# A change to a kernel

A Trainium2 kernel in raw Bass. Each change is traced through the code before it is run; then its result is given, and at the end why.

## The inputs

From the reference program:

~~~python
kernel_name = 'mk_gps_d1_gnn_r16_8e442d'
~~~

The reference program's inputs, by name, type and shape:

~~~text
x: float32 [3125, 256]
src: int32 [50000]
dst: int32 [50000]
edge_type_3: int32 [50000]
L0_gnn_conv_w: float32 [3, 3, 256, 256]
L0_gnn_gru_wih: float32 [3, 768, 256]
L0_gnn_gru_whh: float32 [3, 768, 256]
L0_gnn_gru_bih: float32 [3, 768]
L0_gnn_gru_bhh: float32 [3, 768]
L0_gnn_ln_gamma: float32 [256]
L0_gnn_ln_beta: float32 [256]
L0_mix_Wqkv: float32 [768, 256]
L0_mix_bqkv: float32 [768]
L0_mix_Wproj: float32 [256, 256]
L0_mix_bproj: float32 [256]
L0_mix_temperature: float32 [1, 8, 1, 1]
L0_ffn_Wg: float32 [256, 8]
L0_ffn_bg: float32 [8]
L0_ffn_W1: float32 [8, 256, 1024]
L0_ffn_b1: float32 [8, 1024]
L0_ffn_W2: float32 [8, 1024, 256]
L0_ffn_b2: float32 [8, 256]
~~~

## The kernel

This version passes the check below. Parts that the changes do not touch are left out, as marked.

~~~python
import concourse.bass as bass
from concourse import mybir
from contextlib import ExitStack
import math
F32 = mybir.dt.float32
F16 = mybir.dt.float16
BF16 = mybir.dt.bfloat16
I16 = mybir.dt.int16
I32 = mybir.dt.int32
ALU = mybir.AluOpType
ACT = mybir.ActivationFunctionType
AX = mybir.AxisListType
N, C, E = 3125, 256, 50000
STEPS, TYPES = 3, 3
P = 128
KC = C // P
PT = 112
TILES = 28
NP = PT * TILES
GW = 4 * PT
GROUPS = NP // GW
LAST = N - PT * (TILES - 1)
DT = 48
NKEY = TYPES * DT
TYPEKEY = 0.25
NODST = 4000
EROWS = E // P
EREST = E - EROWS * P
EB = 4
NCH = EB * P
BATCH = 2
NB = (EROWS + BATCH) // BATCH
MB = NB - 1
FIRST = NCH - NB * BATCH
SLABS = 12
NU = TYPES * KC
SIZES = (2 * PT,) + (GW,) * (GROUPS - 1) + (2 * PT,)
GPU = 6
LEAD, LANDS, ARRIVES, COUNTS, GATES, SLACK = 17.0, 2.5, 2.5, 0.56, 1.56, 8.0
BANKS, KEPT, SURE = 3, 3, 1
NULL = 8192.0
MOST = (N - 1) // DT + 1
HEADS, HD = 8, 32
ND = HD // 2 + 1
QUAD = P // HD
PLACES = ND + 1
PIECES = ((0, 5), (5, 9), (9, 13), (13, ND))
VD = HD + 1
# ... lines 49 to 55 stand in the diff
SPARE = NP
def diagonal(j):
    return j % PLACES if j % PLACES == ND else ND - 1 - j % PLACES
def counted(eng, sem, base):
    count = [0]
    def step(ins):
        count[0] += 1
        ins.then_inc(sem, 1)
        eng.wait_ge(sem, base + count[0])
        return count[0]
    return step
def scoped(nc, ctx):
    mine = []
    def sem(name):
        mine.append(nc.alloc_semaphore(name))
        return mine[-1]
    def give_back():
        nc.clear_and_free_semaphores(mine)
        nc.all_engine_barrier()
    ctx.callback(give_back)
    return sem
def gps_layer_kernel(nc, A):
    def sb(name, shape, dt=F32):
        return nc.alloc_sbuf_tensor(name, shape, dt)
    sem = nc.alloc_semaphore
    out = A["out"]
    table0 = nc.dram_tensor("xn_rows", [NP, 2 * C], F16).ap()
    tables = [table0] + [nc.dram_tensor(f"h_rows{s}", [TYPES * NP, 2 * C], F16).ap() for s in (1, 2)]
    hT0 = nc.dram_tensor("xn_cols", [P, KC, NP], F32).ap()
    hTs = [nc.dram_tensor(f"h_cols{s}", [TYPES, P, KC, NP], F32).ap() for s in (1, 2)]
    xf = nc.dram_tensor("xf_rows", [NP, C], F32).ap()
    acc_rows = nc.dram_tensor("acc_rows", [NP + P, C], F32).ap()
    ident = sb("ident", [P, P])
    ones = sb("ones", [1, 512])
    keys = sb("keys", [P, NB * BATCH])
    bases = sb("bases", [1, NB], I32)
    idx0 = sb("idx0", [P, NCH], I32)
    idx1 = sb("idx1", [P, NCH], I32)
    tab = sb("tab", [1, 2], I32)
    main_at = sb("main_at", [1, NB], I32)
    shift = sb("shift", [P, 1])
    iota_keys = sb("iota_keys", [P, NKEY], F16)
    s_z = sem("const_zeroed")
    s_c = sem("const_ready")
    cdve = sem("const_dve")
    iota_d = sb("iota_d", [P, DT], I32)
    with nc.Block() as block:
        @block.gpsimd
        def _(e):
            e.memset(ident[:, :], 0.0).then_inc(s_z, 1)
            e.wait_ge(s_z, 1)
            e.affine_select(out=ident[:, :], in_=ident[:, :], compare_op=ALU.not_equal, fill=1.0,
# ... lines 108 to 117 left out
    landed = [nc.alloc_semaphore(f"g_landed{r}") for r in range(SLABS)]
    with nc.sbuf_tensor("xnT", [P, KC, NP], F32) as xnT:
        ring = xnT[:, :, :].rearrange("p k n -> p (k n)").bitcast(F16)[:, 0:SLABS * BATCH * 2 * C].rearrange("p (r b c) -> p r b c", r=SLABS, b=BATCH)
        with nc.sbuf_tensor("acc_mix", [PT, TILES, C], F32) as acc:
            mix(nc, A, acc, xnT, ident, ones, acc_rows, edges, table0, hT0, ring, landed)
        gnn(nc, A, tables, [hT0] + hTs, idx0, idx1, keys, bases, main_at, shift, tab, iota_keys, ident, acc_rows, xf, ring, landed)
    ffn(nc, A, acc_rows, ident, ones, xf, out)
def mix(nc, A, acc, xnT, ident, ones, acc_rows, edges, rows_to, cols_to, ring, landed):
    q_cols = nc.dram_tensor("q_cols", [KC, P + P // 2, NP], F32).ap()
    with ExitStack() as ctx:
        def sb(name, shape, dt=F32):
            return ctx.enter_context(nc.sbuf_tensor(f"mix_{name}", shape, dt))
# ... lines 130 to 133 left out
        mix_moments(nc, A, acc, xnT, ident, ones, q_cols, K, edges, rows_to, cols_to)
        mix_answers(nc, A, acc, q_cols, K, acc_rows, edges["idx0"], rows_to, ring, landed)
def turned_queries(q_cols, u, a, b):
    q = q_cols[u % KC]
    return bass.AP(q.tensor, q.offset + 4 * a * NP + u // KC * GW, [[NP, P], [4 * NP, b - a], [1, GW]])
# ... lines 139 to 141 left out
def mix_moments(nc, A, acc, xnT, ident, ones, q_cols, K, edges, rows_to, cols_to):
    with ExitStack() as ctx:
        sem = scoped(nc, ctx)
        def sb(name, shape, dt=F32):
            return ctx.enter_context(nc.sbuf_tensor(f"mk_{name}", shape, dt))
        def ps(name, shape):
            return ctx.enter_context(nc.psum_tensor(f"mk_{name}", shape, F32))
# ... lines 149 to 187 left out
        ei = room[:, 0:3 * EB * P].bitcast(I32).rearrange("p (k b q) -> p k b q", k=3, b=EB)
# ... lines 189 to 196 left out
        most_i = line[:, 1232:1233].bitcast(I32)
# ... lines 198 to 200 left out
        S = {n: sem(f"mk_{n}") for n in ("in", "w_in", "bq2", "zero", "mask", "wq", "set", "biased", "bq_in", "bq_sum", "bq", "q_sum", "q_out", "q_norm", "q_root", "q_dve", "q_spread", "q_new",
                                         "kv", "sq", "v", "ss", "root", "small", "ext", "wrap", "linear", "feat", "mm", "sums", "turned", "factor", "out")}
        n_z, n_x, n_t, n_c, n_o, n_g, n_l, n_b, n_v, n_s, n_r = (sem(f"norm_{n}") for n in (
            "zeroed", "rows", "turned", "copied", "stored", "high", "low", "stats", "var", "std", "inverse"))
        x_in = [sem(f"norm_x_in{g}") for g in range(GROUPS)]
        row_stored = [sem(f"norm_row_stored{b}") for b in range(2)]
        e_set, e_in, e_io, e_d, e_row, e_t, e_lim, e_pl, e_low, e_pb = (sem(f"edge_{n}") for n in (
            "set", "loaded", "iota", "dve", "rows", "turned", "limits", "limits_turned", "lows", "lows_spread"))
        e_flag, e_pf = sem("edge_flag"), sem("edge_flag_spread")
# ... lines 210 to 213 left out
        q_stored = [sem(f"mk_q_stored{b}") for b in range(2)]
        r_in = [sem(f"mk_r_in{p}") for p in range(len(PIECES))]
# ... lines 216 to 224 left out
        def dve_edges(e):
# ... lines 226 to 264 left out
            e.sem_inc(e_flag, 1)
# ... lines 266 to 333 left out
        def pe_turn(e, j):
# ... lines 335 to 337 left out
            for t in range(2):
                for k in range(KC):
                    mm = e.transpose(ptt[:, t, k, :], xr[(2 * j + t) % 4][:, k * P:(k + 1) * P], ident[0:PT, 0:PT])
            mm.then_inc(n_t, 1)
        with nc.Block() as block:
            @block.sync
            def _(e):
# ... lines 345 to 347 left out
                load_edges(e, 0, "src")
# ... lines 349 to 383 left out
            def _(e):
# ... lines 385 to 409 left out
                def spread(g):
# ... lines 411 to 413 left out
                    for m in range(KC):
                        for t in range(4):
                            mm = e.matmul(pkv[m][:, t * PT:(t + 1) * PT], qx[:, t * KC + m, :, :].rearrange("p i h -> p (i h)"), ident[0:PT, 0:PT], start=True, stop=True)
                        mm.then_inc(S["q_spread"], 1)
                e.wait_ge(S["bq_in"], 1)
                e.matmul(pm[4][:, 0:KC], bq2i[:, :], ident[0:KC, 0:KC], start=True, stop=True).then_inc(S["bq_sum"], 1)
# ... lines 420 to 565 left out
            def _(e):
# ... lines 567 to 571 left out
                step(e.tensor_reduce(same_head[:, :], ident[:, :].rearrange("p (i h) -> p h i", h=QUAD), AX.X, ALU.add))
                e.sem_inc(S["set"], 1)
# ... lines 574 to 582 left out
                def biases():
# ... lines 584 to 589 left out
                    step(e.tensor_scalar(three[:, :], part[0][:, :], ident[0:3, 0:1], None, ALU.mult))
                    step(e.scalar_tensor_tensor(out=three[:, :], in0=part[1][:, :], scalar=ident[0:3, 1:2], in1=three[:, :], op0=ALU.mult, op1=ALU.add))
                    step(e.scalar_tensor_tensor(out=bias3[:, :], in0=part[2][:, :], scalar=ident[0:3, 2:3], in1=three[:, :], op0=ALU.mult, op1=ALU.add))
                    e.sem_inc(S["biased"], 1)
                def factors():
# ... lines 595 to 603 left out
                    for r in (0, 64):
                        step(e.tensor_copy(unit[r:r + VD, :], ident[r:r + VD, r:r + VD]))
                        step(e.tensor_copy(spread_e[r:r + VD, :, :].rearrange("p (a q) e -> p a q e", q=2)[:, :, r // 64, :], ident[r:r + VD, r + 1:r + VD].unsqueeze(1).to_broadcast([VD, 2, HD])))
                    step(e.tensor_copy(K["window"][:, 0:P // 2], ident[:, P // 2:P]))
                    step(e.tensor_copy(K["window"][:, P // 2:P + P // 2], ident[:, :]))
# ... lines 609 to 641 left out
                def features(i, h):
# ... lines 643 to 646 left out
                    turned = bass.AP(x[0:n, :, :].tensor, x[0:n, h:h + 1, :].offset, [list(a[0]), [E, 2], [1, ND], [1, HD]])
# ... lines 648 to 714 left out
def mix_answers(nc, A, acc, q_cols, K, acc_rows, idx0, rows_from, ring, landed):
    with ExitStack() as ctx:
        sem = scoped(nc, ctx)
        def sb(name, shape, dt=F32):
            return ctx.enter_context(nc.sbuf_tensor(f"ma_{name}", shape, dt))
        def ps(name, shape):
            return ctx.enter_context(nc.psum_tensor(f"ma_{name}", shape, F32))
        UNITS = GROUPS * KC
        RING = 3
        W, M = K["W"], K["M"]
        R = [K["R0"]] + [sb(f"R{i}", [P, ND, GW]) for i in range(1, RING)]
# ... lines 726 to 732 left out
        py = [ps(f"py{b}", [P, GW]) for b in range(2)]
        pz, pden = ps("pz", [P, GW]), ps("pden", [P, GW])
        po = [ps(f"po{b}", [PT, 2, C]) for b in range(2)]
        S = {n: sem(f"ma_{n}") for n in ("in", "T", "same", "small", "feat", "square", "z", "G", "den", "den_out", "inv", "y", "final", "po", "added", "parked")}
        r_in = [[sem(f"ma_r_in{i}{p}") for p in range(len(PIECES))] for i in range(RING)]
        with nc.Block() as block:
            @block.sync
            def _(e):
                def park(g):
                    e.wait_ge(S["added"], 2 * g + 2)
                    e.dma_start(acc_rows[g * GW:(g + 1) * GW, :].rearrange("(i p) c -> p i c", p=PT), acc[:, 4 * g:4 * g + 4, :]).then_inc(S["parked"], 16)
# ... lines 744 to 759 left out
            def _(e):
                for b in range(SLABS):
                    for c in range(BATCH):
                        o = FIRST + (b + 1) * BATCH + c
                        e.indirect_dma_start(ring[:, b, c, :], None, rows_from, bass.IndirectOffsetOnAxis(ap=idx0[:, o:o + 1], axis=0)).then_inc(landed[b], 16)
# ... lines 765 to 767 left out
            def _(e):
                def project(g):
                    e.wait_ge(S["in"], 16)
                    e.wait_ge(S["final"], KC * (g + 1))
                    for b in range(2):
                        if g:
                            e.wait_ge(S["added"], 2 * (g - 1) + b + 1)
# ... lines 775 to 830 left out
            def _(e):
                step = counted(e, S["small"], 0)
                e.tensor_copy(all_same[:, :, :], K["same_head"][:, :].unsqueeze(2).to_broadcast([P, QUAD, HD])).then_inc(S["same"], 1)
                def table(m):
                    x = K["window"][:, :]
                    near = bass.AP(x.tensor, x.offset, [list(x.ap[0]), [1, P], [4, ND]])
# ... lines 837 to 842 left out
                def add(g):
                    for b in range(2):
                        e.wait_ge(S["po"], 2 * g + b + 1)
                        r = acc[:, 4 * g + 2 * b:4 * g + 2 * b + 2, :]
                        e.tensor_tensor(r, r, po[b][:, :, :], ALU.add).then_inc(S["added"], 1)
# ... lines 848 to 912 left out
def gnn(nc, A, tables, cols, idx0, idx1, keys, bases, main_at, shift, tab, iota_keys, ident, acc_rows, xf, ring, landed):
    with ExitStack() as ctx:
        sem = scoped(nc, ctx)
        def sb(name, shape, dt=F32):
            return ctx.enter_context(nc.sbuf_tensor(f"g_{name}", shape, dt))
        def ps(name, shape):
            return ctx.enter_context(nc.psum_tensor(f"g_{name}", shape, F32))
# ... lines 920 to 927 left out
        pre_at = sb("pre_at", [1, NB], I32)
        pre_now = sb("pre_now", [1, 1], I32)
        pre_idx = sb("pre_idx", [P, BATCH], I32)
# ... lines 931 to 945 left out
        S = {n: sem(f"g_{n}") for n in ("w_in", "b_in", "set", "onehot", "batch", "added", "cleared", "pr", "pz", "pi", "ph", "r", "z", "t1", "t2", "n", "d",
                                        "dz", "hnew", "turn", "rows_hi", "rows_lo", "hsum", "zero", "scales", "moments", "spread", "levelled", "outer", "final", "rank", "product", "weights")}
        h_in = [sem(f"g_h_in{i}") for i in range(2)]
        w_type = [sem(f"g_w_type{t}") for t in range(TYPES)]
        row_store = [sem(f"g_row_store{i}") for i in range(2)]
        base_in = [sem(f"g_base_in{i}") for i in range(2)]
        parked_in = [sem(f"g_parked_in{i}") for i in range(2)]
        out_store = [sem(f"g_out_store{i}") for i in range(2)]
        col_store = [sem(f"g_col_store{t}") for t in range(TYPES)]
        V = [{n: sem(f"g{s}_pre_{n}") for n in ("idx", "paced", "onehot", "batch", "added", "now", "seen", "set", "done")} for s in range(STEPS)]
        pre_landed = [nc.alloc_semaphore(f"g{s}_pre_landed") for s in range(STEPS)]
# ... lines 957 to 1002 left out
        def pe_products(e, s, t):
            wi, wm = raw(t)
            e.wait_ge(w_type[t], 32 * (s + 1))
            for j, (bank, free) in enumerate(((pr, "r"), (ph, "t1"), (pi, "t2"), (pz, "z"))):
# ... lines 1007 to 1011 left out
                for k in range(KC):
                    mm = e.matmul(bank[:, 0:384], wm[:, k, m * P:(m + 1) * P], wi[:, k, half * 384:(half + 1) * 384], start=(k == 0), stop=(k == KC - 1))
                mm.then_inc(S["product"], 1)
        def act_products(e, s):
            for t in range(TYPES):
                for j, bank in enumerate((pr, ph, pi, pz)):
                    e.wait_ge(S["product"], 4 * (TYPES * s + t) + j + 1)
                    e.activation(wc[:, t, j // 2, j % 2 * 384:(j % 2 + 1) * 384], bank[:, 0:384], ACT.Copy).then_inc(S["weights"], 1)
# ... lines 1020 to 1029 left out
        def pe_range(e, s, first, end):
            for b in range(first, end):
                e.wait_ge(S["onehot"], s * MB + b + 1)
                if b >= BANKS:
                    e.wait_ge(S["added"], s * MB + b - BANKS + 1)
                e.wait_ge(landed[b % SLABS], landings(s, b))
                count_batch(e, pagg[b % BANKS], ring[:, b % SLABS, :, :], onehot[:, b % 4, :, :], S["batch"])
        def pe_unit(e, s, v):
            q = s * UNITS + v
            _, g, t, m = place(q)
            G, W = s * NG + g, width(g)
            for i, (p, gate, part, first, final, done, free) in enumerate((
# ... lines 1042 to 1049 left out
                if v % NU == 0 and i == 1:
                    e.wait_ge(S["added"], s * MB + batches_needed(g))
# ... lines 1052 to 1059 left out
        def pe_turn(e, s, v):
# ... lines 1061 to 1064 left out
            src = base_of(g) if last(s) else hn[:, t, :, :]
# ... lines 1066 to 1078 left out
            for c in range(2):
                for k in range(KC):
                    mm = e.transpose(ptr[:, c, k * P:(k + 1) * P], src[:, k, (2 * b + c) * PT:(2 * b + c + 1) * PT], ident[:, :])
            mm.then_inc(S["turn"], 1)
        def act_clear(e, s, g):
            if s:
                e.wait_ge(S["added"], s * MB)
# ... lines 1086 to 1089 left out
        def act_unit(e, s, v):
            q = s * UNITS + v
            _, g, t, m = place(q)
            W = width(g)
# ... lines 1094 to 1115 left out
        def dve_pre(e, s):
# ... lines 1117 to 1120 left out
            idx = idx1 if s else idx0
            with e.Fori(0, rounds) as r:
                with e.Fori(0, number) as b:
                    e.tensor_copy(pre_idx[:, :], idx[:, bass.ds(b * BATCH + FIRST, BATCH)]).then_inc(V[s]["idx"], 1)
                    e.scalar_tensor_tensor(out=onehot[:, 0, :, :], in0=iota_keys[:, :].unsqueeze(1).to_broadcast([P, BATCH, NKEY]), scalar=pre_shift[:, 0:1],
                                           in1=keys[:, bass.ds(b * BATCH, BATCH)].unsqueeze(2).to_broadcast([P, BATCH, NKEY]), op0=ALU.add, op1=ALU.is_equal).then_inc(V[s]["onehot"], 1)
                    e.tensor_copy(pre_now[:, :], pre_at[0:1, bass.ds(b, 1)]).then_inc(V[s]["now"], 1)
                    e.wait_ge(V[s]["now"], r * NB + b + 1)
                    e.sem_inc(V[s]["seen"], 1)
# ... lines 1130 to 1132 left out
                    e.tensor_tensor(agg[:, :, bass.ds(o, DT)], agg[:, :, bass.ds(o, DT)], pagg[0][:, :, :], ALU.add).then_inc(V[s]["added"], 1)
                    e.wait_ge(V[s]["added"], r * NB + b + 1)
# ... lines 1135 to 1137 left out
            e.sem_inc(V[s]["done"], 1)
        def dve_add(e, s, b):
            o = e.value_load(main_at[0:1, b + 1:b + 2], min_val=0, max_val=NP)
            e.wait_ge(S["batch"], s * MB + b + 1)
            if b:
                e.wait_ge(S["added"], s * MB + b)
            e.tensor_tensor(agg[:, :, bass.ds(o, DT)], agg[:, :, bass.ds(o, DT)], pagg[b % BANKS][:, :, :], ALU.add).then_inc(S["added"], 1)
# ... lines 1145 to 1216 left out
        def dve_reset_gate(e, s, v):
            q = s * UNITS + v
            _, g, t, m = place(q)
            W = width(g)
# ... lines 1221 to 1225 left out
        def dve_candidate(e, s, v):
            q = s * UNITS + v
            W = width(place(q)[1])
# ... lines 1229 to 1231 left out
        def dve_difference(e, s, v):
            q = s * UNITS + v
            _, g, t, m = place(q)
            G, W = s * NG + g, width(g)
# ... lines 1236 to 1239 left out
        def dve_weigh(e, s, v):
            q = s * UNITS + v
            W = width(place(q)[1])
# ... lines 1243 to 1245 left out
        def dve_new(e, s, v):
            q = s * UNITS + v
            _, g, t, m = place(q)
            G, W = s * NG + g, width(g)
# ... lines 1250 to 1257 left out
            if last(s):
# ... lines 1259 to 1263 left out
                total = base_of(g)[:, m, 0:W]
                e.tensor_tensor(total, total, new, ALU.add).then_inc(S["hsum"], 1)
        with nc.Block() as block:
            @block.gpsimd
            def _(e):
                rounds, number = pre_rounds(e)
                for s in range(STEPS):
# ... lines 1271 to 1273 left out
                    with e.Fori(0, rounds) as r:
                        with e.Fori(0, number) as b:
                            e.wait_ge(V[s]["idx"], r * NB + b + 1)
                            e.sem_inc(V[s]["paced"], 1)
                            for c in range(BATCH):
                                e.indirect_dma_start(pre_ring[:, c, :], None, tables[s], bass.IndirectOffsetOnAxis(ap=pre_idx[:, c:c + 1], axis=0)).then_inc(pre_landed[s], 16)
                    idx = idx1 if s else idx0
                    for b in range(0 if s else SLABS, MB):
                        if s * MB + b >= SLABS:
                            e.wait_ge(S["batch"], s * MB + b - SLABS + 1)
                        for c in range(BATCH):
                            o = FIRST + (b + 1) * BATCH + c
                            e.indirect_dma_start(ring[:, b % SLABS, c, :], None, tables[s], bass.IndirectOffsetOnAxis(ap=idx[:, o:o + 1], axis=0)).then_inc(landed[b % SLABS], 16)
            @block.sync
            def _(e):
                def load_states(G):
# ... lines 1290 to 1295 left out
                    for t in range(TYPES):
                        src = cols[s][t] if s else cols[0]
                        if s:
                            e.wait_ge(col_store[t], 16 * ((s - 1) * NG + g + 1))
                        e.dma_start(hT[G % 2][:, t, :, 0:width(g)], src[:, :, node_at(g):node_at(g) + width(g)]).then_inc(h_in[G % 2], 16)
# ... lines 1301 to 1337 left out
                for v in range(UNITS + 6):
# ... lines 1339 to 1352 left out
                    for o, (g, b, u) in enumerate(ENDS):
                        a = node_at(g) + 2 * b * PT
                        if u == v:
                            if o >= 2:
                                e.wait_ge(out_store[o % 2], 32 * (o // 2))
                            e.dma_start(parked[:, 2 * (o % 2):2 * (o % 2) + 2, :], acc_rows[a:a + 2 * PT, :].rearrange("(a p) c -> p a c", p=PT)).then_inc(parked_in[o % 2], 16)
                        if u + 5 == v:
                            e.wait_ge(S["outer"], o + 1)
                            e.dma_start(acc_rows[a:a + 2 * PT, :].rearrange("(a p) c -> p a c", p=PT), levels[:, 2 * (o % 2):2 * (o % 2) + 2, :]).then_inc(out_store[o % 2], 16)
                            e.wait_ge(S["final"], o + 1)
                            e.dma_start(xf[a:a + 2 * PT, :].rearrange("(a p) c -> p a c", p=PT), parked[:, 2 * (o % 2):2 * (o % 2) + 2, :]).then_inc(out_store[o % 2], 16)
# ... lines 1364 to 1425 left out
                        if 0 < v <= UNITS:
                            dve_new(e, s, v - 1)
                        if v < UNITS:
                            dve_reset_gate(e, s, v)
                            dve_batches(e, s, GPU * v + 5)
                            dve_batches(e, s, GPU * v + 6)
                            dve_candidate(e, s, v)
                        if last(s):
                            dve_scale(e, v, step)
                            dve_moments(e, v, step)
def ffn(nc, A, acc_rows, ident, ones, xf, out):
    with ExitStack() as ctx:
        sem = scoped(nc, ctx)
        def sb(name, shape, dt=F32):
            return ctx.enter_context(nc.sbuf_tensor(f"f_{name}", shape, dt))
        rows = sb("rows", [PT, TILES, C])
        xT = [sb(f"xT{i}", [P, KC, PT]) for i in range(2)]
        wg, bg = sb("wg", [P, KC, XPT]), sb("bg", [PT, XPT])
        none = sb("none", [P, C])
        io_i, io = sb("io_i", [PT, P], I32), sb("io", [PT, P])
        id_i, ids = sb("id_i", [PT, TILES], I32), sb("ids", [PT, TILES])
        before, column = sb("before", [PT, PT]), sb("column", [PT, 1])
        lg, at_top = sb("lg", [PT, TILES, XPT]), sb("at_top", [PT, TILES, XPT])
        top, ew = sb("top", [PT, 2, TILES]), sb("ew", [PT, TILES])
        chosen, weight = sb("chosen", [PT, 2, TILES]), sb("weight", [PT, 2, TILES])
        low, high = sb("low", [PT, TILES]), sb("high", [PT, TILES])
        side, held = sb("side", [PT, 2, TILES]), sb("held", [PT, 2, TILES])
        taken = sb("taken", [PT, TILES, XPT])
        mine = [sb(f"mine{k}", [PT, TILES, XPT]) for k in range(2)]
        run = [sb(f"run{i}", [1, TPAD + TILES, XPT]) for i in range(2)]
        full_i, full = sb("full_i", [1, XPT], I32), [sb(f"full{i}", [1, XPAD + XPT]) for i in range(2)]
        first_tile = sb("first_tile", [1, XPT + 2], I32)
# ... lines 1458 to 1492 stand in the diff
            t1 = e.value_load(first_tile[0:1, x + 1:x + 2], min_val=1, max_val=NFT)
# ... lines 1494 to 1501 stand in the diff
            for k in range(KC):
                mm = e.matmul(pl[:, i, :], xT[i % 2][:, k, :], wg[:, k, :], start=(k == 0), stop=(k == KC - 1))
            mm.then_inc(S["logits"], 1)
        def dve_choose(e, step):
            e.wait_ge(S["made"], 6)
            step(e.tensor_copy(io[:, :], io_i[:, :]))
            step(e.tensor_scalar(ids[:, :], id_i[:, :], -float(SPARE), None, ALU.add))
            iob = io[:, 0:XPT].unsqueeze(1).to_broadcast([PT, TILES, XPT])
            e.wait_ge(S["gate_in"], 32)
            e.wait_ge(S["logits"], TILES)
            step(e.tensor_tensor(lg[:, :, :], pl, bg[:, :].unsqueeze(1).to_broadcast([PT, TILES, XPT]), ALU.add))
            for k in range(2):
                step(e.tensor_reduce(top[:, k, :], lg[:, :, :], AX.X, ALU.max))
                step(e.tensor_tensor(at_top[:, :, :], lg[:, :, :], top[:, k, :].unsqueeze(2).to_broadcast([PT, TILES, XPT]), ALU.is_equal))
                step(e.scalar_tensor_tensor(out=at_top[:, :, :], in0=iob, scalar=-float(XPT), in1=at_top[:, :, :], op0=ALU.add, op1=ALU.mult))
                step(e.tensor_reduce(ew[:, :], at_top[:, :, :], AX.X, ALU.min))
                step(e.tensor_scalar(chosen[:, k, :], ew[:, :], float(XPT), None, ALU.add))
                if k == 0:
                    step(e.tensor_tensor(mine[0][:, :, :], iob, chosen[:, 0, :].unsqueeze(2).to_broadcast([PT, TILES, XPT]), ALU.is_equal))
                    step(e.scalar_tensor_tensor(out=lg[:, :, :], in0=mine[0][:, :, :], scalar=-3.0e38, in1=lg[:, :, :], op0=ALU.mult, op1=ALU.add))
            e.tensor_tensor(top[:, 1, :], top[:, 1, :], top[:, 0, :], ALU.subtract).then_inc(S["gap"], 1)
            step(e.tensor_tensor(low[:, :], chosen[:, 0, :], chosen[:, 1, :], ALU.min))
            step(e.tensor_tensor(high[:, :], chosen[:, 0, :], chosen[:, 1, :], ALU.max))
            for k, c in enumerate((low, high)):
                step(e.tensor_tensor(mine[k][:, :, :], iob, c[:, :].unsqueeze(2).to_broadcast([PT, TILES, XPT]), ALU.is_equal))
            e.tensor_tensor(taken[:, :, :], mine[0][:, :, :], mine[1][:, :, :], ALU.add).then_inc(S["taken"], 1)
        def dve_weights(e, step):
            e.wait_ge(S["exp"], 1)
            step(e.tensor_scalar(top[:, 0, :], ew[:, :], 1.0, None, ALU.add))
            step(e.reciprocal(held[:, 0, :], top[:, 0, :]))
            step(e.tensor_tensor(held[:, 1, :], ew[:, :], held[:, 0, :], ALU.mult))
            step(e.tensor_tensor(side[:, 0, :], chosen[:, 0, :], chosen[:, 1, :], ALU.is_lt))
            step(e.tensor_tensor(side[:, 1, :], chosen[:, 0, :], chosen[:, 1, :], ALU.is_gt))
            for k in range(2):
                step(e.tensor_tensor(weight[:, k, :], side[:, k, :], held[:, 0, :], ALU.mult))
                step(e.tensor_tensor(top[:, k, :], side[:, 1 - k, :], held[:, 1, :], ALU.mult))
                step(e.tensor_tensor(weight[:, k, :], weight[:, k, :], top[:, k, :], ALU.add))
        def dve_place(e, step):
            e.wait_ge(S["counts"], 1)
            step(e.tensor_copy(run[0][:, TPAD:, :], pc.rearrange("p (t x) -> p t x", x=XPT)))
            n = 0
            while 1 << n < TILES:
                d = 1 << n
                step(e.tensor_tensor(run[1 - n % 2][:, TPAD:, :], run[n % 2][:, TPAD:, :], run[n % 2][:, TPAD - d:TPAD + TILES - d, :], ALU.add))
                n += 1
            upto = run[n % 2]
            step(e.tensor_scalar(full[0][:, XPAD:], upto[:, TPAD + TILES - 1, :], 1.0, float(ST - 1), ALU.max, ALU.add))
            step(e.tensor_copy(full_i[:, :], full[0][:, XPAD:]))
            step(e.tensor_scalar(full_i[:, :], full_i[:, :], ST.bit_length() - 1, None, ALU.logical_shift_right))
            step(e.tensor_copy(full[0][:, XPAD:], full_i[:, :]))
            n = 0
            while 1 << n < XPT:
                d = 1 << n
                step(e.tensor_tensor(full[1 - n % 2][:, XPAD:], full[n % 2][:, XPAD:], full[n % 2][:, XPAD - d:XPAD + XPT - d], ALU.add))
                n += 1
            starts, spare = full[n % 2], full[1 - n % 2]
            step(e.tensor_scalar(spare[:, XPAD:], starts[:, XPAD - 1:XPAD + XPT - 1], float(ST), None, ALU.mult))
            e.tensor_tensor(offset[:, :, :], upto[:, TPAD - 1:TPAD + TILES - 1, :], spare[:, XPAD:].unsqueeze(1).to_broadcast([1, TILES, XPT]), ALU.add).then_inc(S["offsets"], 1)
            step(e.tensor_copy(first_tile[:, 0:XPT + 1], starts[:, XPAD - 1:]))
            step(e.tensor_scalar(first_tile[:, XPT + 1:XPT + 2], starts[:, XPAD + XPT - 1:], 1.0, None, ALU.add))
            e.sem_inc(S["placed"], 1)
            e.wait_ge(S["ranks"], 1)
            for k in range(2):
                step(e.tensor_tensor(mine[k][:, :, :], mine[k][:, :, :], pk.rearrange("p (t x) -> p t x", x=XPT), ALU.mult))
                step(e.tensor_reduce(posf[:, k, :], mine[k][:, :, :], AX.X, ALU.add))
            step(e.tensor_copy(pos[:, :, :], posf[:, :, :]))
            step(e.tensor_scalar(part_i[:, 0, :, :], pos[:, :, :], P - 1, None, ALU.bitwise_and))
# ... lines 1569 to 1575 stand in the diff
                    e.wait_ge(S["found"], j - 1)
                b = row_and_weight[j % 2]
                e.tensor_tensor(block_of[:, :, :], io[:, 0:BLOCKS].unsqueeze(1).to_broadcast([PT, HALF, BLOCKS]),
                                part[:, 1, k, i:i + HALF].unsqueeze(2).to_broadcast([PT, HALF, BLOCKS]), ALU.is_equal).then_inc(S["lane"], 1)
                e.tensor_tensor(lane[j % 2], io[:, :].unsqueeze(1).to_broadcast([PT, HALF, P]),
                                part[:, 0, k, i:i + HALF].unsqueeze(2).to_broadcast([PT, HALF, P]), ALU.is_equal).then_inc(S["lane"], 1)
                e.wait_ge(S["lane"], 4 * j + 2)
                e.tensor_tensor(b[:, :, 0:BLOCKS], block_of[:, :, :], row_less[:, k, i:i + HALF].unsqueeze(2).to_broadcast([PT, HALF, BLOCKS]), ALU.mult).then_inc(S["lane"], 1)
                e.tensor_tensor(b[:, :, BLOCKS:], block_of[:, :, :], weight[:, k, i:i + HALF].unsqueeze(2).to_broadcast([PT, HALF, BLOCKS]), ALU.mult).then_inc(S["lane"], 1)
                e.wait_ge(S["lane"], 4 * j + 4)
        with nc.Block() as block:
            @block.sync
            def _(e):
                def load(x):
                    e.dma_start(w1[:, x % 2, :, :], A["L0_ffn_W1"][x].rearrange("(k p) n -> p k n", p=P)).then_inc(x_in[x % 2], 16)
                    e.dma_start(w2[:, x % 2, :, :], A["L0_ffn_W2"][x].rearrange("(k p) n -> p k n", p=P)).then_inc(x_in[x % 2], 16)
                for i in range(4):
                    e.dma_start(rows[:, 7 * i:7 * i + 7, :], xf[7 * i * PT:(7 * i + 7) * PT, :].rearrange("(i p) c -> p i c", p=PT)).then_inc(rows_in[i], 16)
                    if i:
                        continue
                    e.dma_start(wg[:, :, :], A["L0_ffn_Wg"].rearrange("(k p) n -> p k n", p=P)).then_inc(S["gate_in"], 16)
                    e.dma_start(bg[:, :], A["L0_ffn_bg"].rearrange("(a n) -> a n", a=1).to_broadcast([PT, XPT])).then_inc(S["gate_in"], 16)
                e.dma_start(b1[:, :, :], A["b1T"]).then_inc(S["bias"], 16)
                e.dma_start(b2[:, :, :], A["L0_ffn_b2"].rearrange("(a x) c -> a x c", a=1).to_broadcast([P, XPT, C])).then_inc(S["bias"], 16)
                load(0)
                e.wait_ge(S["set"], 1)
                e.dma_start(acc_rows[SPARE:SPARE + P, :], none[:, :]).then_inc(S["zeroed"], 16)
                load(1)
                e.wait_ge(S["placed"], 1)
# ... lines 1605 to 1613 stand in the diff
            def _(e):
                e.iota(io_i[:, :], [[1, P]], base=0, channel_multiplier=0).then_inc(S["made"], 1)
                e.iota(id_i[:, :], [[PT, TILES]], base=0, channel_multiplier=1).then_inc(S["made"], 1)
                e.memset(column[:, :], 1.0).then_inc(S["made"], 1)
                e.memset(before[:, :], 1.0).then_inc(S["made"], 1)
                e.wait_ge(S["made"], 4)
                e.affine_select(out=before[:, :], in_=before[:, :], compare_op=ALU.is_gt, fill=0.0,
# ... lines 1621 to 1656 stand in the diff
                        e.wait_ge(rows_in[i // 7], 16)
                    if i >= 2:
                        e.wait_ge(S["copied"], i - 1)
                    for k in range(KC):
                        mm = e.transpose(pt[i % 2][:, k, :], rows[:, i, k * P:(k + 1) * P], ident[0:PT, 0:PT])
                    mm.then_inc(S["turned"], 1)
                    if i:
                        pe_gate(e, i - 1)
                pe_gate(e, TILES - 1)
                e.wait_ge(S["taken"], 1)
                flat = taken[:, :, :].rearrange("p t x -> p (t x)")
                e.matmul(pc, column[:, :], flat, start=True, stop=True).then_inc(S["counts"], 1)
                e.matmul(pk, before[:, :], flat, start=True, stop=False)
                e.wait_ge(S["offsets"], 1)
                e.matmul(pk, ones[0:1, 0:PT], offset[:, :, :].rearrange("p t x -> p (t x)"), start=False, stop=True).then_inc(S["ranks"], 1)
                for j in range(4):
                    e.wait_ge(S["lane"], 4 * j + 4)
# ... lines 1674 to 1680 stand in the diff
                    with expert_tiles(e, x) as t:
                        e.wait_ge(S["xcopied"], t + 1)
                        for m in range(HC):
                            e.wait_ge(S["hidden"], t * HC + m + 1)
# ... lines 1685 to 1698 stand in the diff
                    e.wait_ge(S["turned"], i + 1)
                    if i >= 2:
                        e.wait_ge(S["logits"], i - 1)
                    e.activation(xT[i % 2][:, :, :], pt[i % 2], ACT.Copy).then_inc(S["copied"], 1)
                e.wait_ge(S["gap"], 1)
                e.activation(ew[:, :], top[:, 1, :], ACT.Exp).then_inc(S["exp"], 1)
                e.wait_ge(S["bias"], 32)
                e.wait_ge(S["placed"], 1)
                e.wait_ge(S["xturned"], 2)
                e.activation(slotsT[:, :, 0:ST], px, ACT.Copy).then_inc(S["xcopied"], 1)
                for x in range(XPT):
                    with expert_tiles(e, x) as t:
# ... lines 1711 to 1717 stand in the diff
            @block.vector
            def _(e):
                step = counted(e, S["dve"], 0)
                e.memset(none[:, :], 0.0).then_inc(S["set"], 1)
                for i in range(2):
                    step(e.memset(run[i][:, 0:TPAD, :], 0.0))
                    step(e.memset(full[i][:, 0:XPAD], 0.0))
                dve_choose(e, step)
                dve_weights(e, step)
                dve_place(e, step)
                step(e.tensor_tensor(row_less[:, :, :], ids[:, :].unsqueeze(1).to_broadcast([PT, 2, TILES]), part[:, 0, :, :], ALU.subtract))
                dve_lanes(e)
                e.wait_ge(S["found"], 4)
                e.wait_ge(S["made"], 7)
                step(e.tensor_copy(lane_f[:, :], lane_i[:, :]))
                step(e.tensor_scalar(idx[:, 0:SLOTS // P], found[:, 0:SLOTS // P], lane_f[:, 0:1], None, ALU.add))
# ... lines 1734 to 1748 stand in the diff
    from concourse import mybir as _mybir
    from concourse.bass_utils import run_bass_kernel_spmd as _run
    i = {k: _np.asarray(v) for k, v in inputs.items()}
    laid = {n: i[n] for n in ("x", "src", "dst", "edge_type_3", "L0_gnn_ln_gamma", "L0_gnn_ln_beta", "L0_mix_bqkv",
                              "L0_mix_bproj", "L0_mix_temperature", "L0_ffn_Wg", "L0_ffn_bg", "L0_ffn_W1",
                              "L0_ffn_W2", "L0_ffn_b2")}
    laid["convT"] = i["L0_gnn_conv_w"].transpose(0, 1, 3, 2)
    laid["wihT"] = i["L0_gnn_gru_wih"].transpose(0, 2, 1)
    laid["whhT"] = i["L0_gnn_gru_whh"].transpose(0, 2, 1)
    laid["bihT"] = i["L0_gnn_gru_bih"].reshape(3, 6, 128).transpose(2, 0, 1)
    laid["bhhT"] = i["L0_gnn_gru_bhh"].reshape(3, 6, 128).transpose(2, 0, 1)
    laid["WqkvT"] = i["L0_mix_Wqkv"].T
    laid["WprojT"] = i["L0_mix_Wproj"].T
    laid["b1T"] = i["L0_ffn_b1"].reshape(8, 8, 128).transpose(2, 0, 1)
    nc = _bacc.Bacc("TRN2", target_bir_lowering=False, num_devices=1)
    arrays, A = {}, {}
    for name, a in laid.items():
        a = _np.ascontiguousarray(a)
        arrays[f"in_{name}"] = a
        A[name] = nc.dram_tensor(f"in_{name}", a.shape, _mybir.dt.from_np(a.dtype), kind="ExternalInput").ap()
    A["out"] = nc.dram_tensor("out_0", (3125, 256), F32, kind="ExternalOutput").ap()
    gps_layer_kernel(nc, A)
    r = _run(nc, [arrays], core_ids=[0])
    return r.results[0]["out_0"]
~~~

## The check

Each version is built for the chip and then run in the instruction-level simulator with its race detector on. The run must end, and the outputs must be finite and agree with the reference within bounds. A version can fail by a data race, a semaphore race, a deadlock, NaN or inf, wrong values, a read of memory that it has not written, or a refusal by the build. The simulator fills memory that was never written with NaN and refuses most reads of bytes that still belong to an earlier tile.

## Change 1, to the kernel above

~~~diff
--- before.py
+++ after.py
@@ -49,7 +49,7 @@
 SC = float(HD) ** 0.25
 XPT, HID = 8, 1024
 HC = HID // P
-ST = 2 * P
+ST = P
 SLOTS = (2 * NP // ST + XPT) * ST
 HALF = TILES // 2
 TPAD, XPAD = 16, 4
@@ -1458,35 +1458,35 @@
         offset = sb("offset", [1, TILES, XPT])
         posf, pos = sb("posf", [PT, 2, TILES]), sb("pos", [PT, 2, TILES], I32)
         part_i, part = sb("part_i", [PT, 2, 2, TILES], I32), sb("part", [PT, 2, 2, TILES])
-        idx, now, past = sb("idx", [P, SLOTS // P + 4], I32), sb("now", [P, 2], I32), sb("past", [P, 2], I32)
+        idx, now, past = sb("idx", [P, SLOTS // P + 4], I32), sb("now", [P, 1], I32), sb("past", [P, 1], I32)
         src = sb("src", [P, SLOTS // P + 4], I32)
         lane_i, lane_f = sb("lane_i", [P, 1], I32), sb("lane_f", [P, 1])
         row_less = sb("row_less", [PT, 2, TILES])
         slot_weight = sb("slot_weight", [P, SLOTS // P])
-        xg = sb("xg", [P, 2, C])
+        xg = sb("xg", [P, C])
         slotsT = sb("slotsT", [P, KC, SLOTS + ST])
-        early = slotsT[0:PT, 0, :]
+        early = slotsT[0:PT, :, :].rearrange("p k n -> p (k n)")
+        BLOCKS = SLOTS // P
         lane = [early[:, i * HALF * P:(i + 1) * HALF * P].rearrange("p (t n) -> p t n", t=HALF) for i in range(2)]
-        block_of = early[:, 4 * HALF * (P // 2):5 * HALF * (P // 2)].rearrange("p (t n) -> p t n", t=HALF)
-        row_and_weight = [early[:, (5 + 2 * i) * HALF * (P // 2):(7 + 2 * i) * HALF * (P // 2)].rearrange("p (t n) -> p t n", t=HALF) for i in range(2)]
+        block_of = early[:, 2 * HALF * P:2 * HALF * P + HALF * BLOCKS].rearrange("p (t n) -> p t n", t=HALF)
+        row_and_weight = [early[:, SLOTS + ST + 2 * i * HALF * BLOCKS:SLOTS + ST + 2 * (i + 1) * HALF * BLOCKS].rearrange("p (t n) -> p t n", t=HALF) for i in range(2)]
         b1, b2 = sb("b1", [P, XPT, HC]), sb("b2", [P, XPT, C])
         w1, w2 = sb("w1", [P, 2, KC, HID]), sb("w2", [P, 2, HC, C])
-        hid, ys = sb("hid", [P, HC, ST]), sb("ys", [P, 2, C])
+        hid, ys = sb("hid", [P, HC, ST]), sb("ys", [P, C])
         bank = [ctx.enter_context(nc.psum_tensor(f"f_bank{i}", [P, 512], F32)) for i in range(8)]
         pt = [bank[i][:, 0:KC * PT].rearrange("p (k n) -> p k n", k=KC) for i in range(2)]
         pl = bank[2][0:PT, 0:TILES * XPT].rearrange("p (t x) -> p t x", x=XPT)
         pc, pk = bank[3][0:1, 0:TILES * XPT], bank[4][0:PT, 0:TILES * XPT]
         found = bank[7][:, 0:2 * (SLOTS // P)]
         p1 = [bank[i][:, 0:ST] for i in range(4)]
-        p2 = [bank[4 + i][:, 0:C] for i in range(2)]
-        px = bank[6][:, :].rearrange("p (k n) -> p k n", k=KC)
+        p2 = bank[4][:, 0:C]
+        px = bank[6][:, 0:KC * ST].rearrange("p (k n) -> p k n", k=KC)
         S = {n: sem(f"f_{n}") for n in ("dve", "turned", "copied", "logits", "set", "made", "gate_in", "zeroed",
                                         "gap", "exp", "taken", "counts", "offsets", "ranks", "placed", "lane", "found", "idx", "bias",
-                                        "now", "xturned", "xcopied", "hidden_sum", "hidden", "expert_sum", "result", "plain", "past", "added", "stored", "paced")}
+                                        "now", "xturned", "xcopied", "hidden_sum", "hidden", "expert_sum", "result", "plain", "past", "stored", "paced")}
         x_in = [sem(f"f_expert_in{i}") for i in range(2)]
         rows_in = [sem(f"f_rows_in{i}") for i in range(4)]
-        x_st = [sem(f"f_expert_stored{i}") for i in range(2)]
-        fetched = nc.alloc_semaphore("f_fetched")
+        fetched, added = nc.alloc_semaphore("f_fetched"), nc.alloc_semaphore("f_added_rows")
         NFT = SLOTS // ST
         def expert_tiles(e, x):
             t0 = e.value_load(first_tile[0:1, x:x + 1], min_val=0, max_val=NFT - 1)
@@ -1494,8 +1494,7 @@
             return e.Fori(t0, t1)
         def pe_turn_slots(e):
             for k in range(KC):
-                for c in range(2):
-                    mm = e.transpose(px[:, k, c * P:(c + 1) * P], xg[:, c, k * P:(k + 1) * P], ident[:, :])
+                mm = e.transpose(px[:, k, :], xg[:, k * P:(k + 1) * P], ident[:, :])
             mm.then_inc(S["xturned"], 1)
         def pe_gate(e, i):
             e.wait_ge(S["copied"], i + 1)
@@ -1569,7 +1568,6 @@
             step(e.tensor_scalar(part_i[:, 1, :, :], pos[:, :, :], P.bit_length() - 1, None, ALU.logical_shift_right))
             step(e.tensor_copy(part[:, :, :, :], part_i[:, :, :, :]))
         def dve_lanes(e):
-            BLOCKS = SLOTS // P
             for j in range(4):
                 k, i = j // 2, j % 2 * HALF
                 if j >= 2:
@@ -1605,9 +1603,9 @@
                 total = e.value_load(first_tile[0:1, XPT:XPT + 1], min_val=1, max_val=NFT)
                 for x in range(1, XPT - 1):
                     before_x = e.value_load(first_tile[0:1, x:x + 1], min_val=1, max_val=NFT)
-                    e.wait_ge(S["expert_sum"], before_x * 2 + 2)
+                    e.wait_ge(S["expert_sum"], before_x + 1)
                     load(x + 1)
-                e.wait_ge(S["added"], total * 2 + 2)
+                e.wait_ge(added, total * 16 + 16)
                 e.dma_start(out[:, :], acc_rows[0:N, :]).then_inc(S["stored"], 16)
                 e.wait_ge(S["stored"], 16)
             @block.gpsimd
@@ -1621,36 +1619,34 @@
                                 base=0, pattern=[[1, PT]], channel_multiplier=-1).then_inc(S["made"], 1)
                 e.iota(lane_i[:, :], [[1, 1]], base=SPARE, channel_multiplier=1).then_inc(S["made"], 1)
                 e.memset(src[:, :], 0).then_inc(S["made"], 1)
+                e.wait_ge(S["made"], 7)
                 e.wait_ge(S["zeroed"], 16)
+                e.indirect_dma_start(acc_rows, bass.IndirectOffsetOnAxis(ap=lane_i[:, 0:1], axis=0), none[:, :], None, compute_op=ALU.add).then_inc(added, 16)
                 e.wait_ge(S["idx"], 1)
                 total = e.value_load(first_tile[0:1, XPT:XPT + 1], min_val=1, max_val=NFT)
                 def fetch(n):
-                    for c in range(2):
-                        e.indirect_dma_start(xg[:, c, :], None, xf, bass.IndirectOffsetOnAxis(ap=n[:, c:c + 1], axis=0)).then_inc(fetched, 16)
-                fetch(src[:, 0:2])
+                    e.indirect_dma_start(xg[:, :], None, xf, bass.IndirectOffsetOnAxis(ap=n, axis=0)).then_inc(fetched, 16)
+                fetch(src[:, 0:1])
                 e.wait_ge(S["xturned"], 2)
                 e.sem_inc(S["paced"], 1)
-                fetch(src[:, 2:4])
+                fetch(src[:, 1:2])
                 with e.Fori(0, total) as t:
                     e.wait_ge(S["xturned"], t + 3)
-                    e.tensor_copy(now[:, :], src[:, bass.ds(t * 2 + 4, 2)]).then_inc(S["now"], 1)
+                    e.tensor_copy(now[:, :], src[:, bass.ds(t + 2, 1)]).then_inc(S["now"], 1)
                     e.wait_ge(S["now"], t + 1)
                     e.sem_inc(S["paced"], 1)
-                    fetch(now)
-                    e.tensor_copy(past[:, :], idx[:, bass.ds(t * 2, 2)]).then_inc(S["past"], 1)
+                    fetch(now[:, 0:1])
+                    e.tensor_copy(past[:, :], idx[:, bass.ds(t, 1)]).then_inc(S["past"], 1)
                     e.wait_ge(S["past"], t + 1)
-                    for c in range(2):
-                        e.wait_ge(S["result"], t * 2 + c + 1 + 2)
-                        e.sem_inc(S["paced"], 1)
-                        e.indirect_dma_start(acc_rows, bass.IndirectOffsetOnAxis(ap=past[:, c:c + 1], axis=0), ys[:, c, :], None, compute_op=ALU.add).then_inc(x_st[c], 16)
-                        e.wait_ge(x_st[c], t * 16 + 16)
-                        e.sem_inc(S["added"], 1)
+                    e.wait_ge(S["result"], t + 1 + 1)
+                    e.sem_inc(S["paced"], 1)
+                    e.indirect_dma_start(acc_rows, bass.IndirectOffsetOnAxis(ap=past[:, 0:1], axis=0), ys[:, :], None, compute_op=ALU.add).then_inc(added, 16)
             @block.tensor
             def _(e):
                 e.sem_inc(S["xturned"], 1)
                 e.sem_inc(S["hidden"], 4)
-                e.sem_inc(S["result"], 2)
-                e.sem_inc(S["expert_sum"], 2)
+                e.sem_inc(S["result"], 1)
+                e.sem_inc(S["expert_sum"], 1)
                 e.wait_ge(S["gate_in"], 32)
                 for i in range(TILES):
                     if i % 7 == 0:
@@ -1674,7 +1670,7 @@
                     for i in range(HALF):
                         mm = e.matmul(found, lane[j % 2][:, i, :], row_and_weight[j % 2][:, i, :], start=(j == 0 and i == 0), stop=(j == 3 and i == HALF - 1))
                     mm.then_inc(S["found"], 1)
-                e.wait_ge(fetched, 32)
+                e.wait_ge(fetched, 16)
                 pe_turn_slots(e)
                 for x in range(XPT):
                     e.wait_ge(x_in[x % 2], 32 * (x // 2 + 1))
@@ -1685,14 +1681,13 @@
                             for k in range(KC):
                                 mm = e.matmul(p1[m % 4], w1[:, x % 2, k, m * P:(m + 1) * P], slotsT[:, k, bass.ds(t * ST, ST)], start=(k == 0), stop=(k == KC - 1))
                             mm.then_inc(S["hidden_sum"], 1)
-                        e.wait_ge(fetched, t * 32 + 64)
+                        e.wait_ge(fetched, t * 16 + 32)
                         pe_turn_slots(e)
-                        e.wait_ge(S["hidden"], (t + 1) * HC + 4)
-                        for c in range(2):
-                            e.wait_ge(S["result"], t * 2 + c + 1)
-                            for m in range(HC):
-                                mm = e.matmul(p2[c], hid[:, m, c * P:(c + 1) * P], w2[:, x % 2, m, :], start=(m == 0), stop=(m == HC - 1))
-                            mm.then_inc(S["expert_sum"], 1)
+                        e.wait_ge(S["result"], t + 1)
+                        for m in range(HC):
+                            e.wait_ge(S["hidden"], t * HC + m + 1 + 4)
+                            mm = e.matmul(p2, hid[:, m, :], w2[:, x % 2, m, :], start=(m == 0), stop=(m == HC - 1))
+                        mm.then_inc(S["expert_sum"], 1)
             @block.scalar
             def _(e):
                 for i in range(TILES):
@@ -1711,7 +1706,7 @@
                         for m in range(HC):
                             e.wait_ge(S["hidden_sum"], t * HC + m + 1)
                             if m == 0:
-                                e.wait_ge(S["expert_sum"], t * 2 + 2)
+                                e.wait_ge(S["expert_sum"], t + 1)
                             e.activation(hid[:, m, :], p1[m % 4], ACT.Gelu, bias=b1[:, x, m:m + 1]).then_inc(S["hidden"], 1)
                         e.wait_ge(S["xturned"], t + 3)
                         e.activation(slotsT[:, :, bass.ds(t * ST + ST, ST)], px, ACT.Copy).then_inc(S["xcopied"], 1)
@@ -1734,15 +1729,13 @@
                 e.tensor_scalar(src[:, 0:SLOTS // P], idx[:, 0:SLOTS // P], NP - 1, None, ALU.min).then_inc(S["idx"], 1)
                 step(e.tensor_copy(slot_weight[:, :], found[:, SLOTS // P:]))
                 e.wait_ge(S["bias"], 32)
-                e.sem_inc(S["added"], 2)
                 for x in range(XPT):
                     with expert_tiles(e, x) as t:
-                        for c in range(2):
-                            e.wait_ge(S["expert_sum"], t * 2 + c + 1 + 2)
-                            e.wait_ge(S["added"], t * 2 + c + 1)
-                            e.tensor_tensor(ys[:, c, :], p2[c], b2[:, x, :], ALU.add).then_inc(S["plain"], 1)
-                            e.wait_ge(S["plain"], t * 2 + c + 1)
-                            e.tensor_tensor(ys[:, c, :], ys[:, c, :], slot_weight[:, bass.ds(t * 2 + c, 1)].to_broadcast([P, C]), ALU.mult).then_inc(S["result"], 1)
+                        e.wait_ge(S["expert_sum"], t + 1 + 1)
+                        e.wait_ge(added, t * 16 + 16)
+                        e.tensor_tensor(ys[:, :], p2, b2[:, x, :], ALU.add).then_inc(S["plain"], 1)
+                        e.wait_ge(S["plain"], t + 1)
+                        e.tensor_tensor(ys[:, :], ys[:, :], slot_weight[:, bass.ds(t, 1)].to_broadcast([P, C]), ALU.mult).then_inc(S["result"], 1)
 def kernel(**inputs):
     import numpy as _np
     import concourse.bacc as _bacc
~~~

### Trace

1. Hunks in diff order.
- `ST = P`: tile size 128, and with it `SLOTS`, `NFT`, the tile shift.
- Buffers: `now`, `past`, `xg`, `ys`, `hid` shrink; `early` spans both k planes of `slotsT`; `block_of` shrinks and `row_and_weight` moves.
- PSUM: `p2` is bank 4 only; `px` is 256 columns of bank 6; `p1` is 128 columns of banks 0 to 3.
- Semaphores: `x_st` and `S["added"]` go; the unscoped `added` comes.
- `pe_turn_slots`: one transpose per k.
- `dve_lanes`: `BLOCKS` moves out.
- sync: waits on `expert_sum` and `added` are rescaled.
- gpsimd: a zero accumulate to the spare rows; one fetch and one accumulate per tile, the wait on `x_st` removed.
- PE, ACT, DVE: counts per tile; PE waits on `hidden` per m.

2. Sizes. 2*NP = 6272 = 49*128, so `SLOTS` = 57*128 = 7296, `NFT` = `BLOCKS` = 57. `full` is (max(count,1)+127) >> 7 per expert. Total pairs 6272 give at most 56 tiles for nonempty experts, and an empty expert's single tile takes the place of a rounding tile, so the total stays within 57. The `value_load` bounds hold, `ST.bit_length() - 1` is 7, and `starts` times 128 agrees with `P.bit_length() - 1` in `part_i`.

3. Does the aliased scratch overlap? `early` has 2*7424 = 14848 columns. `lane` takes 0:3584, `block_of` 3584:4382 (14*57 = 798), `row_and_weight` 7424:9020 and 9020:10616. All are disjoint, and each weight piece has 14*114 columns. `found` is 114 columns of bank 7, matching the moving operand. ACT's first write to `slotsT[:, :, 0:ST]` hits columns 0:128 and 7424:7552. It waits for `xturned` 2, which follows `fetched` 16, `idx` and `e.wait_ge(S["found"], 4)`. The scratch is dead by then.

4. Index columns. `src` has 61 columns, all zeroed by the memset; DVE rewrites 0:57. The largest `t + 2` is 58. `idx` is read at most at 56, `slot_weight` at 56. ACT's last tile ends at 57*128+128 = 7424, the plane width. No overrun.

5. The added first accumulate. `made` counts iota, iota, two memsets, `affine_select`, iota of `lane_i`, memset of `src`: 7, so `e.wait_ge(S["made"], 7)` covers `lane_i`. `zeroed` 16 follows sync's wait for `S["set"]`, so `none` is written and the spare rows are zero. Rows 3136 to 3263 are distinct and inside NP+P = 3264. Accumulation is issued from GpSimd, as the DMA page requires.

6. Fetch loop. PE gives `xturned` 1; `fetch(src[:, 0:1])` gives `fetched` 16; the turn gives `xturned` 2, freeing `xg` for tile 1. At t=0 PE waits 32, turns, `xturned` is 3; gpsimd passes `t + 3` and fetches tile 2. At t=20 PE waits 352 = 22 fetches, and the next fetch follows turn 21. One fetch is in flight each time, so no mixed increment meets the wait. `now` is rewritten after `xturned` t+3; that turn waited for the preceding fetch's full count, so its offset read is over. The last fetch goes unwaited, its semaphore unscoped. This closes `now` and `xg`.

7. PE and ACT. `hidden` starts at 4. For m=5 of tile 2, PE's wait is 16+5+1 = 22, meaning activation 17 (m=1) has released bank 1. `p2`'s waits t*8+m+5 mean activation m of tile t is done. ACT's `expert_sum` t+1 means tile t-1 no longer reads `hid`. PE overwrites bank 4 only after `result` t+1, after DVE's read for tile t-1. `px` is rewritten after `xcopied` t+1. Only one group accumulates in bank 4, since the turn goes to bank 6 before it. `pk`, also in bank 4, was consumed before `idx`.

8. Is there a cycle? Tile 0: sums, activations, turn 1 from fetch 1, `p2`, DVE on `expert_sum` 2 and `added` 16, `result` 2, accumulate. Tile 1's turn needs fetch 2, issued after turn 1 and before gpsimd's wait for `result`. No cycle. Sync's `before_x + 1` means every tile of expert x-1 is finished, so weight slot (x+1)%2 is free.

9. The count of `added`. DVE at tile t waits t*16+16: the zero accumulate plus tiles 0 to t-1. Accumulate t is issued only after `result` t+2, hence after that DVE wait. Two accumulates are never in flight together, `ys` is not rewritten early, and no read-modify-write of `acc_rows` is lost. Sync's total*16+16 covers all of them. This closes `ys` and `acc_rows`.

10. Does the removed gpsimd wait protect anything else? It also stood between accumulate t-1, whose offsets are `past[:, 0:1]`, and the next `tensor_copy(past[:, :], ...)`. Now, after issuing accumulate 0, iteration 1 on gpsimd waits `xturned` 4, copies `now`, waits `S["now"]` 2, fetches, then writes `past`. `xturned` 4 is turn 2, inside PE's tile 1, ahead of its `e.wait_ge(S["result"], t + 1)`. That turn depends on `fetched` 48, `hidden` and `xcopied`, none of which waits for `added`. DVE does wait for `added` 32 in tile 1, but gpsimd learns of it through `result` 3, which is waited for after the `past` write. `S["past"]` counts copies only.

11. Can queue order cover this? The Trainium skill's GPSIMD page states that consecutive Pool instructions are not a barrier between the Q7 cores, and its DMA page has a Q7 pair generating software descriptors. Queue order alone therefore does not put another core's share of the `past` copy after the descriptor generation for accumulate t-1. `S["now"]` marks the copy of `now`, not the accumulate's completion. If the offset read counts until the DMA completes, it is an unordered read and write of the same 128 words. If it counts as over at issue, it is harmless. The Trainium skill does not say when the offset read is over.

12. Weighing. Sizes, aliases, banks, counts and accumulations close. One access stays open: the single `past` buffer rewritten at t=1 with no wait on `added` by gpsimd, where the old code had `e.wait_ge(x_st[c], t * 16 + 16)`. It recurs for every t of at least 1, whatever the routing. The forecast is a data race on `past`, with real doubt because an offset read that ends at issue would let the version pass.

Verdict before the run: it fails with a data race (chance of passing: 46 in 100).

### Result

The version failed with a data race.

~~~text
RaceCondition: Single-core race (core 0)
WRITE(f_past) without proper synchronization with prior op READ(f_past) that updates f_added_rows to 32, but this WRITE only waited on f_added_rows >= 16 since its last clear or decrement (208 increments before that are not counted).
Prior Instruction I-33293 :  PL DMACopy out=[dt.float32@acc_rows_set:[[256, 3264], [1, 256]]] in=[dt.float32@f_ys_set:[[256, 128], [1, 256]], dt.int32@f_past_set:[[1, 128], [1, 1]], R[Pool_last_index_33291]] queue=qPoolDynamic mode=Copy oob_is_err=True cce_op=AluOpType.add single_packet=False ant_dge_precooked=False  update:S[f_added_rows]+=16
Current Instruction I-33283 :  PL TensorCopy out=[dt.int32@f_past_set:[[1, 128], [1, 1]]] in=[dt.int32@f_idx_set:R[Pool_tmp_33286][[61, 128], [1, 1]]]  update:S[f_past]++1
~~~

## Trying a fix

Steps 10 and 12 found it: `tensor_copy(past[:, :], ...)` (I-33283) writes `f_past` knowing only `f_added_rows >= 16`, the zero accumulate, while accumulate 0 (I-33293), which raises it to 32, still reads its offsets. The repair makes gpsimd wait for accumulate t-1 before the copy.

~~~diff
--- before.py
+++ after.py
@@ -1637,4 +1637,5 @@
                     e.sem_inc(S["paced"], 1)
                     fetch(now[:, 0:1])
+                    e.wait_ge(added, t * 16 + 16)
                     e.tensor_copy(past[:, :], idx[:, bass.ds(t, 1)]).then_inc(S["past"], 1)
                     e.wait_ge(S["past"], t + 1)
~~~

Before the copy at tile t, t + 1 accumulates have been issued, so `t * 16 + 16` is their exact full count and no increment is left to mix in. All of them are already in flight, and the next fetch is issued before the wait, so no cycle arises. The same wait orders successive accumulates on gpsimd. The remaining risk is a second fault in the rescaled counts or the moved scratch that this race hid. Chance of passing: 89 in 100.

The patched version passed the check.

The run confirms that the added wait orders the `past` copy; the patched version was not run on a chip. It cures the fault. It gives up the overlap of accumulate t-1 with that copy; two `past` buffers would be another place to mend. The forecast's "All of them are already in flight" is false: accumulates before t-1 have completed, since DVE waited for them before `result` t+1.

## Why change 1 failed

The deciding rule is the checker's message: an indirect DMA's read of its offset words lasts until its completion increment. Before the change, `e.wait_ge(x_st[c], t * 16 + 16)` held Pool after each accumulate, so every later write of `past` came after it. Whether a chip would be harmed is unclear: if the offset words have been read before the next Pool instruction starts, only the checker objects.

The trace in hindsight. Steps 10 and 12 decided it: the lost `x_st` wait, then the single `past` buffer rewritten with no wait on `added` by gpsimd. The result settles step 11's open question for the checker: the offset read counts until completion. For a chip it stays open. Step 11's path through descriptor generation on other cores rested partly on inference.

The doubts closed on `now`, `xg`, `ys` and `acc_rows`, in steps 6 and 9, fit the patched version, which passes with those lines unchanged. The trace named no second fault.

To carry over. When a change drops a completion wait after an indirect DMA, list all its operands, the offset words included. Check that every later write to what it reads, and every later access to what it writes, on whatever engine, is still ordered after that completion, for example by a direct wait or through another engine that waited for it.
